# A change to a kernel

A Trainium2 kernel in raw Bass. Each change is traced through the code before it is run; then its result is given, and at the end why.

## The kernel

This version passes the check below. Parts that the changes do not touch are left out, as marked.

~~~python
from contextlib import ExitStack
import concourse.bass as bass
from concourse import mybir
from concourse.bass import IndirectOffsetOnAxis
F32 = mybir.dt.float32
I32 = mybir.dt.int32
BF16 = mybir.dt.bfloat16
ALU = mybir.AluOpType
ACT = mybir.ActivationFunctionType
AX = mybir.AxisListType
P = 128
N, FIN = 3125, 16
E = 103125
NB = -(-N // P)
# ... lines 15 to 30 left out
T = -(-E // (P * 8)) * 8
FULL = E // T
TAIL = E - FULL * T
W = 8
HID, L = 128, 4
NREL, NBAS, NTYPE = 90, 30, 8
J = 4
Q = T // J
KS = 32
# ... lines 40 to 49 left out
def gnn_kernel(nc, a, out):
    with ExitStack() as ctx:
        def sb(name, shape, dt=F32, st=None):
            return (st or ctx).enter_context(nc.sbuf_tensor(name, shape, dt))
        def dram(name, shape, dt=F32):
            return nc.dram_tensor(name, shape, dt, kind="Internal").ap()
        def sem(name):
            return ctx.enter_context(nc.semaphore(name))
# ... lines 58 to 71 left out
        v_chain, a_chain, p_chain = Chain("v_chain"), Chain("a_chain"), Chain("p_chain")
        sp_dma, pool_dma, act_dma = Chain("sp_dma"), Chain("pool_dma"), Chain("act_dma")
# ... lines 74 to 78 left out
        list_s = dram("list_by_src", [P * NT + T, W])
# ... lines 80 to 86 left out
        meet_at = dram("meet_at", [4, NIP], I32)
        meet_l2 = dram("meet_l2", [NIP // G, 2 * G], I32)
# ... lines 89 to 95 left out
        iota8 = sb("iota8", [P, NTYPE])
        x = sb("x", [P, NB, FIN])
        nodev = sb("nodev", [P, NB])
# ... lines 99 to 102 left out
        nrm_d = sb("nrm_d", [P, NB, NTYPE])
        nothing = sb("nothing", [P, 512], BF16)
        a_rows = sb("a_rows", [P, 2, FIN])
        a_cols = sb("a_cols", [FIN, 3])
        ps = ctx.enter_context(nc.psum_tensor("ps", [P, 8 * 512], F32))
        banks = [ps[:, 512 * i:512 * (i + 1)] for i in range(8)]
        def by_edge(dst, src, lo=0, hi=T):
            pairs, full16 = [], FULL // 16 * 16
            for p0, p1 in ((0, full16), (full16, FULL)):
                v = src[p0 * T:p1 * T]
                v = v.rearrange("(p t) -> p t", t=T) if len(src.shape) == 1 else v.rearrange("(p t) k -> p t k", t=T)
                pairs.append((dst[p0:p1], v[:, lo:hi]))
            n = min(hi, TAIL) - lo
            if n > 0:
                v = src[FULL * T + lo:FULL * T + lo + n]
# ... lines 118 to 130 stand in the diff
                    p_chain(pool, pool.memset(ident[:, :], 0.0))
                    p_chain(pool, pool.affine_select(out=ident[:, :], in_=ident[:, :], compare_op=ALU.not_equal,
                                                     fill=1.0, base=0, pattern=[[-1, P]], channel_multiplier=1))
                    kw = dict(allow_small_or_imprecise_dtypes=True)
                    p_chain(pool, pool.iota(iota_row[:, :], [[1, P]], base=0, channel_multiplier=0, **kw))
                    p_chain(pool, pool.iota(iota_p[:, :], [[0, 1]], base=0, channel_multiplier=1, **kw))
# ... lines 137 to 161 stand in the diff
                    v_chain(dve, dve.tensor_copy(a_rows[:, :, :], banks[0][:, 0:32].rearrange("p (k i) -> p k i", k=2)))
                    v_chain(dve, dve.tensor_copy(a_cols[:, :], banks[1][0:FIN, 0:3]))
                @block.tensor
                def _(pe):
                    pe.wait_ge(to_pe.sem, b_pe + 1)
                    pe.matmul(banks[0][:, 0:16], wab[:, 0, :], ws[:, :], start=True, stop=True)
                    pe.matmul(banks[0][:, 16:32], wab[:, 1, :], ws[:, :], start=True, stop=True)
                    pe.matmul(banks[1][0:FIN, 0:3], ws[:, :], wa[:, :], start=True, stop=True).then_inc(from_pe.sem, 1)
        n_b = sb("n_b", [P, NB])
        at_b = sb("at_b", [P, NB])
        nxt = sb("nxt", [P, 1])
        same = sb("same", [P, P])
        before = sb("before", [P, P])
        lower = sb("lower", [P, P])
        tri = sb("tri", [P, P])
        mine = sb("mine", [P, J, NB])
        with ExitStack() as st:
            rec = sb("rec", [P, T, W], F32, st)
            sbf = sb("sbf", [P, T], BF16, st)
# ... lines 181 to 193 stand in the diff
                padt = sb("padt", [P, NT // 8, W], F32, sa)
                iota_dump = sb("iota_dump", [P, T], F32, sa)
                s_row = sb("s_row", [P, P], F32, sa)
# ... lines 197 to 254 stand in the diff
                        v_chain(dve, dve.tensor_copy(p_int[:, 0:1], iota_p[:, :]))
                        v_chain(dve, dve.tensor_scalar(p_int[:, 1:2], p_int[:, 0:1], KS - 1, None, ALU.bitwise_and))
                        v_chain(dve, dve.tensor_scalar(p_int[:, 2:3], p_int[:, 0:1], KS.bit_length() - 1, None, ALU.arith_shift_right))
                        v_chain(dve, dve.tensor_copy(s_col[:, 0:2], p_int[:, 1:3]))
                        v_chain(dve, dve.tensor_scalar(s_col[:, 2:3], s_col[:, 1:2], 0.0, None, ALU.is_equal))
                        dve.wait_ge(s_rows, 1)
                        v_chain(dve, dve.tensor_scalar(same[:, :], s_row[:, :], s_col[:, 0:1], None, ALU.is_equal))
                        v_chain(dve, dve.tensor_scalar(before[:, :], j_row[:, :], s_col[:, 1:2], None, ALU.is_gt))
# ... lines 263 to 288 stand in the diff
            off = sb("off", [P, NB], F32, st)
            tot = sb("tot", [P, 2], F32, st)
            toti = sb("toti", [P, 1], I32, st)
            oht = sb("oht_p", [P, 2, 2 * P], F32, st)
            ohtb = sb("ohtb_p", [P, 2, 2 * P], BF16, st)
            apart = sb("apart", [P, 2, 2, J, P], BF16, st)
            eqm = sb("eqm", [P, 2, 2 * J, P], BF16, st)
            starts = sb("starts", [P, 2, 2, J, NB], F32, st)
            picked = sb("picked", [P, 2 * J, NB], F32, st)
            posf = sb("posf", [P, 2 * J], F32, st)
            posi = sb("posi", [P, 3, 2 * J], I32, st)
# ... lines 300 to 306 stand in the diff
            scattered = [sem("scattered0"), sem("scattered1")]
            upto_ex = upto[:, 0:NB * Q].rearrange("p (d q) -> p d q", d=NB)
            upto_in = upto[:, 1:1 + NB * Q].rearrange("p (d q) -> p d q", d=NB)
            ohd_f = ohd[:, :, :, :].rearrange("p q j d -> p (q j) d")
            HQ = Q // 2
            QB = 20
            CB = [(q, min(QB, Q - q)) for q in range(0, Q, QB)]
            NBT = Q // 2
            def batches(eng, step):
# ... lines 316 to 322 left out
            with nc.Block() as block:
                @block.gpsimd
                def _(pool):
                    def scatter(b, h, i, more):
                        pool.wait_ge(ring_ready, b + 1)
                        pool_gate(pool)
                        for c in range(2 * J):
                            pool.indirect_dma_start(list_s[:, :], IndirectOffsetOnAxis(ap=rpos[:, h, c:c + 1], axis=0),
                                                    ring[:, h, c, :], None).then_inc(scattered[h], 16)
                    batches(pool, scatter)
                    for h in range(2):
                        pool.wait_ge(scattered[h], (NBT + 1 - h) // 2 * 2 * J * 16)
                @block.tensor
                def _(pe):
                    for b, (q0, nq) in enumerate(CB):
                        if b >= 2:
                            pe.wait_ge(s_evd, 2 * (b - 1))
                            pe.wait_ge(s_eva, 2 * (b - 1))
# ... lines 341 to 347 stand in the diff
                                          ohd[:, q, :, :].rearrange("p j d -> p (j d)"), start=True, stop=True)
                        m.then_inc(s_cnt, 1)
                    pe.wait_ge(s_sum, 1)
                    pe.matmul(banks[5][:, 0:NB], same[:, :], cnt[:, :], start=True, stop=True)
                    pe.matmul(banks[5][:, NB:2 * NB], before[:, :], cnt[:, :], start=True, stop=True).then_inc(s_two, 1)
                    pe.wait_ge(s_sum, 2)
                    pe.matmul(banks[6][:, 0:1], lower[:, :], tot[:, 0:1], start=True, stop=True).then_inc(s_two, 1)
                    def turn(b, h):
                        if not isinstance(b, int) or b >= 2:
                            pe.wait_ge(r_cp, b - 1)
                        for i in range(2):
                            m = pe.transpose(banks[7 * h][:, 0:P].bitcast(BF16)[:, i * P:(i + 1) * P],
                                             ohs[:, bass.ds(2 * b + i, 1), :, :].rearrange("p q j s -> p (q j s)"), identb[:, :])
# ... lines 361 to 369 left out
                    def pairs(b, h):
# ... lines 371 to 373 left out
                        for i in range(2):
                            r = banks[5 + h][:, i * J * NB:(i + 1) * J * NB]
                            pe.matmul(r, oht[:, h, i * P:(i + 1) * P], starts[:, h, i, :, :].rearrange("p j d -> p (j d)"), start=True, stop=False)
                            for j in range(J):
                                m = pe.matmul(r[:, j * NB:(j + 1) * NB], eqm[:, h, i * J + j, :],
                                              ohd_f[:, bass.ds((2 * b + i) * J + j, 1), :].rearrange("p q d -> p (q d)"),
                                              start=False, stop=(j == J - 1))
# ... lines 381 to 391 left out
                def count_of(b, j):
                    q0, nq = CB[b]
                    n = -(-nq // 5)
                    src = ps[KS * j:KS * (j + 1), 2048 * (b % 2):2048 * (b % 2) + 512 * n].rearrange("p (k c) -> p k c", c=512)
                    w = min(5, nq)
                    src = src[:, :, 0:w * J * NB].rearrange("p k (q j d) -> p k q j d", q=w, j=J)[:, :, :, j, :].rearrange("p k q d -> p d k q")
                    return upto_in[KS * j:KS * (j + 1), :, q0:q0 + nq].rearrange("p d (k q) -> p d k q", k=n), src
                @block.scalar
                def _(act):
                    for b in range(len(CB)):
                        act.wait_ge(s_cnt, b + 1)
                        for j in (2, 3):
                            d, v = count_of(b, j)
                            act.activation(d, v, ACT.Copy).then_inc(s_eva, 1)
                    def step(b, h):
# ... lines 407 to 410 left out
                        act.activation(oht[:, h, :], got, ACT.Copy)
                        for j in range(J):
                            rows = slice(KS * j, KS * (j + 1))
                            act.activation(apart[rows, h, :, j, :], got[rows, :].rearrange("p (i e) -> p i e", i=2), ACT.Copy)
                        act.activation(ohtb[:, h, :], got, ACT.Copy).then_inc(r_cp, 1)
                    step(0, 0)
                    step(1, 1)
                    def later(b, h, i, more):
                        if more or b + 2 < NBT:
                            step(b + 2, h)
                    batches(act, later)
                @block.vector
                def _(dve):
                    v_chain(dve, dve.memset(upto[:, 0:1], 0.0))
                    v_chain(dve, dve.memset(apart[:, :, :, :, :], 0.0))
                    v_chain(dve, dve.tensor_copy(identb[:, :], ident[:, :]))
# ... lines 427 to 435 stand in the diff
                    for b in range(len(CB)):
                        dve.wait_ge(s_cnt, b + 1)
                        for j in (0, 1):
                            d, v = count_of(b, j)
                            dve.tensor_copy(d, v).then_inc(s_evd, 1)
                    dve.wait_ge(s_evd, 2 * len(CB))
                    dve.wait_ge(s_eva, 2 * len(CB))
                    v_chain(dve, dve.tensor_tensor_scan(upto[:, 1:1 + NB * Q], upto[:, 1:1 + NB * Q], upto[:, 1:1 + NB * Q], 0.0, ALU.add, ALU.bypass))
                    dve.tensor_tensor(cnt[:, :], upto_in[:, :, Q - 1], upto_ex[:, :, 0], ALU.subtract).then_inc(s_sum, 1)
# ... lines 445 to 447 left out
                    v_chain(dve, dve.tensor_scalar(tot[:, 0:1], tot[:, 0:1], float(P - 1), None, ALU.add))
# ... lines 449 to 458 left out
                    v_chain(dve, dve.tensor_scalar(tot[:, 1:2], banks[6][:, 0:1], float(P), None, ALU.mult))
                    v_chain(dve, dve.tensor_scalar(at_b[:, :], at_b[:, :], tot[:, 1:2], None, ALU.add))
                    v_chain(dve, dve.tensor_tensor(off[:, :], off[:, :], at_b[:, :], ALU.add))
                    v_chain(dve, dve.tensor_tensor(upto_ex[:, :, :], upto_ex[:, :, :], off[:, :, None].to_broadcast([P, NB, Q]), ALU.add))
                    def masked(b, h):
# ... lines 464 to 466 left out
                        dve.tensor_tensor(starts[:, h, :, :, :],
                                          upto_ex[:, :, bass.ds(2 * b, 2)].rearrange("p d q -> p q d")[:, :, None, :].to_broadcast([P, 2, J, NB]),
                                          mine[:, None, :, :].to_broadcast([P, 2, J, NB]), ALU.mult)
                        for i in range(2):
                            m = dve.tensor_tensor(eqm[:, h, J * i:J * (i + 1), :], banks[1 + 2 * h + i].rearrange("p (j e) -> p j e", j=J),
                                                  tri[:, None, :].to_broadcast([P, J, P]), ALU.mult)
                        m.then_inc(r_eqm, 1)
                    def place(b, h, i):
# ... lines 475 to 478 left out
                        then(dve.tensor_tensor(picked[:, :, :], banks[5 + h][:, 0:2 * J * NB].rearrange("p (c d) -> p c d", d=NB),
                                               ohd_f[:, bass.ds(2 * J * b, 2 * J), :], ALU.mult), 1)
# ... lines 481 to 485 left out
                        then(dve.scalar_tensor_tensor(posf[:, :], posi[:, 1, :], float(NT), posi[:, 2, :], ALU.mult, ALU.add), 5)
                        if not isinstance(b, int) or b >= 2:
                            dve.wait_ge(scattered[h], i * (2 * J * 16))
                        dve.tensor_copy(ring[:, h, :, :].rearrange("p (q j) w -> p q j w", j=J),
                                        rec[:, :, :].rearrange("p (j q) w -> p q j w", j=J)[:, bass.ds(2 * b, 2), :, :])
                        dve.tensor_tensor(rpos[:, h, :].rearrange("p (q j) -> p q j", j=J), posf[:, :].rearrange("p (q j) -> p q j", j=J),
                                          dump[:, :].rearrange("p (j q) -> p q j", j=J)[:, bass.ds(2 * b, 2), :], ALU.add).then_inc(ring_ready, 1)
# ... lines 493 to 498 left out
        col_p = sb("col_p", [P, NT], I32)
        loc_p = sb("loc_p", [P, NT])
        w_p = sb("w_p", [P, NT])
        at_p = sb("at_p", [1, G3, 4], I32)
        to_p = sb("to_p", [1, G3 // 2, 8], I32)
        rel_s = sb("rel_s", [P, NT], I32)
# ... lines 505 to 507 left out
        with ExitStack() as st:
# ... lines 509 to 513 left out
            li = sb("li", [P, 2, NT], I32, st)
# ... lines 515 to 524 left out
            bi = sb("bi", [32, 3, NB], I32, st)
# ... lines 526 to 532 left out
            mi = sb("mi", [P, 4, IC], I32, st)
            mf = sb("mf", [P, 5, IC], F32, st)
            meet = sb("meet", [P, 2, IC], F32, st)
            at_i = sb("at_i", [P, 4, IC], I32, st)
            l2_i = sb("l2_i", [P, IC // G, 2 * G], I32, st)
# ... lines 538 to 545 left out
            b_l, b_rows, b_cum, b_pre, b_meet, b_tm, b_const = (sem("b_" + n) for n in ("l", "rows", "cum", "pre", "meet", "tm", "const"))
# ... lines 547 to 552 left out
            with nc.Block() as block:
# ... lines 554 to 564 left out
                def _(sp):
# ... lines 566 to 568 left out
                    sp_dma(sp, sp.dma_start(bucket_rows.rearrange("r (s d) -> s r d", s=NB), bf[B0, 3:5, :]), 16)
                    sp.dma_start(cum_row[:, :], bucket_rows[0:1, :].to_broadcast([P, NB * NB])).then_inc(b_rows, 16)
                    sp.dma_start(v_row[:, :], bucket_rows[1:2, :].to_broadcast([P, NB * NB])).then_inc(b_rows, 16)
                    sp.wait_ge(b_meet, 1)
                    sp_dma(sp, sp.dma_start(meet_rows.rearrange("r (p c) -> p r c", p=P), meet[:, :, :]), 16)
                    sp.dma_start(t_row[:, :], meet_rows[0:1, 0:NIN].to_broadcast([P, NIN])).then_inc(b_tm, 16)
                    sp.dma_start(d_row[:, :], meet_rows[1:2, 0:NIN].to_broadcast([P, NIN])).then_inc(b_tm, 16)
# ... lines 576 to 623 left out
                def _(dve):
# ... lines 625 to 639 left out
                    v_chain(dve, dve.tensor_scalar(bf[B0, 0, :], bf[B0, 0, :], 2048.0, float(KS), ALU.add, ALU.mult))
# ... lines 641 to 646 left out
                    v_chain(dve, dve.tensor_scalar(blk_s[0:1, :], blkt[0:1, :], float(P), None, ALU.mult))
# ... lines 648 to 654 left out
                    for c in range(IC):
                        v_chain(dve, dve.scalar_tensor_tensor(junk[:, :], iota_k[:, :], kk[:, c:c + 1], v_row[:, :], ALU.is_equal, ALU.mult,
                                                              accum_out=vv[:, c:c + 1]))
                    v_chain(dve, dve.tensor_copy(mi[:, 0, :], vv[:, :]))
                    v_chain(dve, dve.tensor_scalar(mi[:, 1, :], mi[:, 0, :], KS - 1, None, ALU.bitwise_and))
                    v_chain(dve, dve.tensor_scalar(mi[:, 0, :], mi[:, 0, :], KS.bit_length() - 1, None, ALU.arith_shift_right))
                    v_chain(dve, dve.tensor_copy(mf[:, 0:2, :], mi[:, 0:2, :]))
                    v_chain(dve, dve.scalar_tensor_tensor(meet[:, 0, :], mf[:, 0, :], -2048.0, iv[:, :], ALU.add, ALU.add))
                    v_chain(dve, dve.tensor_scalar(mf[:, 2, :], vv[:, :], 0.0, FAR, ALU.is_equal, ALU.mult))
                    dve.scalar_tensor_tensor(meet[:, 1, :], mf[:, 1, :], float(P), mf[:, 2, :], ALU.mult, ALU.subtract).then_inc(b_meet, 1)
# ... lines 665 to 668 left out
                    v_chain(dve, dve.tensor_scalar(mf[:, 3, :], mf[:, 3, :], float(NB - 1), None, ALU.min))
# ... lines 670 to 674 left out
                    v_chain(dve, dve.tensor_scalar(at_i[:, 1, :], mf[:, 3, :], float(P), None, ALU.mult))
                    v_chain(dve, dve.scalar_tensor_tensor(at_i[:, 2, :], mf[:, 1, :], 56.0, mf[:, 4, :], ALU.mult, ALU.add))
                    v_chain(dve, dve.tensor_scalar(at_i[:, 3, :], mf[:, 1, :], float(P), None, ALU.mult))
                    v_chain(dve, dve.tensor_scalar(l2_i[:, :, G:2 * G], mf[:, 1, :].rearrange("p (g j) -> p g j", j=G), 32.0, None, ALU.mult))
                    v_chain(dve, dve.scalar_tensor_tensor(mf[:, 2, :], meet[:, 0, :], 0.0, mf[:, 2, :], ALU.max, ALU.add))
                    dve.tensor_scalar(l2_i[:, :, 0:G], mf[:, 2, :].rearrange("p (g j) -> p g j", j=G), float(NT2 - 1), None, ALU.min).then_inc(b_meet, 1)
# ... lines 681 to 687 left out
                    v_chain(dve, dve.tensor_scalar(li[:, 0, :], li[:, 1, :], NTYPE - 1, None, ALU.bitwise_and))
                    v_chain(dve, dve.tensor_copy(typ_s[:, :], li[:, 0, :]))
                    v_chain(dve, dve.tensor_scalar(rel_s[:, :], li[:, 1, :], NTYPE.bit_length() - 1, None, ALU.arith_shift_right))
# ... lines 691 to 697 left out
                    v_chain(dve, dve.scalar_tensor_tensor(blkt[:, :], blkt[:, :], float(P), loc_s[:, :], ALU.mult, ALU.add))
                    v_chain(dve, dve.scalar_tensor_tensor(rel_s[:, :], blkt[:, :], float(NREL), rel_s[:, :], ALU.mult, ALU.add))
                    dve.wait_ge(b_tm, 32)
                    for c in range(8):
                        dve.tensor_scalar(sel[0:C8, c, :], t_row[0:C8, :], tcol[0:C8, c:c + 1], None, ALU.is_equal).then_inc(b_sel, 1)
# ... lines 703 to 718 left out
            ci = sb("ci", [P, 3, 8], I32, st)
# ... lines 720 to 725 left out
            with nc.Block() as block:
# ... lines 727 to 747 left out
                def _(act):
                    rows = rowbuf[0:C8, :, :, :].rearrange("t k c p -> t c k p")
                    act.activation(ea12[0:C8, :, 0, :, :], rows, ACT.Copy).then_inc(c_ea, 1)
                    act.wait_ge(c_free, 1)
                    act.activation(ea12[0:C8, :, 1, :, :], rows, ACT.Copy).then_inc(c_ea, 1)
                    act.wait_ge(c_free, 2)
                    act.activation(ea12[0:C8, :, 2, :, :], rows, ACT.Copy).then_inc(c_ea, 1)
# ... lines 755 to 785 left out
                def _(dve):
# ... lines 787 to 793 left out
                    rows = rowbuf[0:C8, :, :, :].rearrange("t k c p -> t c k p")
                    then(dve.tensor_scalar(blkc[0:C8, 1, :], low, float((NB - 1) * P), None, ALU.min))
# ... lines 796 to 802 left out
                    then(dve.scalar_tensor_tensor(mine_a, rank, float(NA), single, ALU.is_lt, ALU.mult))
                    then(dve.tensor_scalar(rank, rank, float(NA), None, ALU.min))
# ... lines 805 to 823 left out
                    for c in range(8):
                        dve.tensor_scalar(perm[0:C8, c, :], iota_n[0:C8, :], pos_a[:, c:c + 1], None, ALU.is_equal).then_inc(c_pos, 1)
# ... lines 826 to 833 left out
                    for q in range(2):
                        dve.wait_ge(c_ea, q + 1)
                        dve.tensor_tensor(rows, rows, ea12[0:C8, :, q, :, :], ALU.subtract).then_inc(c_free, 1)
                    for i in range(2):
# ... lines 838 to 841 left out
                        dve.tensor_scalar(col_p[:, at], banks[5][:, 0:HN], float(NP - 1), None, ALU.min)
# ... lines 843 to 879 left out
        def edge_pass(mode, table, wide, width):
# ... lines 881 to 898 left out
            with ExitStack() as st:
                from_at = sb(f"from_at{turn}", [1, NIN], I32, st)
                to_at = sb(f"to_at{turn}", [1, NIN], I32, st)
# ... lines 902 to 905 left out
                oh8 = sb(f"oh8_i{turn}", [P, U, M, NTYPE], F32, st)
                rhs = sb(f"rhs_i{turn}", [P, U, M, stride], dt, st)
                with nc.Block() as block:
                    @block.sync
                    def _(sp):
                        sp.dma_start(from_at[:, :], meet_at[(1 if fourth else 0):(2 if fourth else 1), 0:NIN]).then_inc(i_at, 16)
                        sp.dma_start(to_at[:, :], meet_at[(3 if masked else 2):(4 if masked else 3), 0:NIN]).then_inc(i_at, 16)
                        def fetch(k, h):
# ... lines 914 to 916 left out
                            sp.dma_start(places[:, h, :], place_i[0:1, bass.ds(n * M * P, M * P)].to_broadcast([P, M * P])).then_inc(i_pl[h], 16)
# ... lines 918 to 973 left out
                    def _(act):
                        act.wait_ge(i_at, 32 * (turn + 1))
                        def take(k, h):
# ... lines 977 to 980 left out
                            act.activation(rhs[:, h, :, 0:48], got_at(h).rearrange("p (j f) -> p j f", j=M), ACT.Copy).then_inc(i_rhs, 1)
                        def copy(k, h):
# ... lines 983 to 988 left out
                            for j in range(own, M):
                                if fourth:
                                    m = act.activation(near[:, h, j, :].rearrange("p (q f) -> p q f", q=3), table[:, :, bass.ds(at[j], P)], ACT.Copy)
                                else:
                                    m = act.activation(near[:, h, j, :], table[:, bass.ds(at[j if masked else j - own], 48)], ACT.Copy)
# ... lines 994 to 1002 left out
                    def _(dve):
                        def build(k, h):
# ... lines 1005 to 1010 left out
                            dve.tensor_scalar(oht[:, h, :], places[:, h, :], iota_p[:, 0:1], None, ALU.is_equal)
                            if mode != "second":
                                o8 = oh8[:, h, :, :] if masked else rhs[:, h, :, 48:56]
                                dve.tensor_tensor(o8, iota8[:, None, :].to_broadcast([P, M, NTYPE]),
                                                  typ_i[:, bass.ds(n * M, M)][:, :, None].to_broadcast([P, M, NTYPE]), ALU.is_equal)
                            dve.tensor_tensor(ohi[:, h, :, :], iota_row[:, None, :].to_broadcast([P, M, P]),
                                              dst_i[:, bass.ds(n * M, M)][:, :, None].to_broadcast([P, M, P]), ALU.is_equal).then_inc(i_oh, 1)
                        def mask(k, h):
# ... lines 1019 to 1021 left out
                            f = P // NTYPE
                            o8 = oh8[:, h, :, :, None].to_broadcast([P, M, NTYPE, f])
                            got = (got_at(h).rearrange("p (j f) -> p j f", j=M)[:, :, None, :].to_broadcast([P, M, NTYPE, f]) if third else
                                   got_at(h).rearrange("p (j r f) -> p j r f", j=M, r=NTYPE))
                            dve.tensor_tensor(rhs[:, h, :, :].rearrange("p j (r f) -> p j r f", r=NTYPE), got, o8, ALU.mult).then_inc(i_rhs, 1)
# ... lines 1027 to 1035 left out
        def split(dve, parts, src, tmp_):
            hi, mid, lo = parts
            v_chain(dve, dve.tensor_copy(hi, src))
            v_chain(dve, dve.tensor_tensor(tmp_, src, hi, ALU.subtract))
            v_chain(dve, dve.tensor_copy(mid, tmp_))
            v_chain(dve, dve.tensor_tensor(tmp_, tmp_, mid, ALU.subtract))
            v_chain(dve, dve.tensor_copy(lo, tmp_))
# ... lines 1043 to 1047 left out
        def message_pass():
            with ExitStack() as st:
                idx = sb("idx_m", [P, U, G], I32, st)
# ... lines 1051 to 1054 left out
                at_m = sb("at_m", [1, NIN * 2], I32, st)
                with nc.Block() as block:
# ... lines 1057 to 1088 left out
                    def _(act):
                        def indices(k, h):
# ... lines 1091 to 1094 left out
                            act.activation(idx[:, h, :], rel_s[:, bass.ds((k * U + h) * G, G)], ACT.Copy).then_inc(d_idx, 1)
                        def step(k, h):
# ... lines 1097 to 1102 left out
                            act.activation(rhs[:, bass.ds(n * G, G), 16:32], got[:, h, :, 0:16], ACT.Copy)
                            act.wait_ge(d_part, n + 1)
                            for j in range(G):
                                m = act.activation(rhs[:, bass.ds(n * G + j, 1), 0:16].rearrange("p t f -> p (t f)"), got[:, h, j, 0:16], ACT.Copy,
                                                   scale=gate[:, h, j:j + 1])
# ... lines 1108 to 1112 left out
                    def _(dve):
                        def build(k, h):
# ... lines 1115 to 1117 left out
                            dve.tensor_tensor(ohi[:, h, :, :], iota_row[:, None, :].to_broadcast([P, G, P]),
                                              dst_i[:, bass.ds(n * G, G)][:, :, None].to_broadcast([P, G, P]), ALU.is_equal).then_inc(d_ohi, 1)
# ... lines 1120 to 1168 left out
        def row(t, f=FIN):
            return t[:, None, :].to_broadcast([P, NB, f])
        def each(t, f=FIN):
            return t[:, :, None].to_broadcast([P, NB, f])
# ... lines 1173 to 1186 left out
        def load(pairs):
            with nc.Block() as block:
                @block.sync
                def _(sp):
                    with nc.allow_non_contiguous_dma(reason="small weights"):
                        for d, s_ in pairs:
                            sp.dma_start(d, s_).then_inc(sp_dma.sem, 16)
                            sp_dma.n += 16
                    sp.wait_ge(sp_dma.sem, sp_dma.n)
        def save(pairs):
            load(pairs)
        def column(v):
            return v.rearrange("(p a) -> p a", a=1)
        def spread(v, n):
            return v.rearrange("(a n) -> a n", a=1).to_broadcast([P, n])
        with ExitStack() as st:
# ... lines 1203 to 1210 left out
            hT = sb("hT", [FIN, NP], F32, st)
            h1T = sb("h1T", [FIN, NP], F32, st)
            load([(w1a[:, :], a["L0_gnn_w1a"]), (w1b[:, :], a["L0_gnn_w1b"]), (w2a[:, :], a["L0_gnn_w2a"]),
                  (w2b[:, :], a["L0_gnn_w2b"]), (b1a[:, :], column(a["L0_gnn_b1a"])), (b2a[:, :], column(a["L0_gnn_b2a"])),
                  (b1b[:, :], spread(a["L0_gnn_b1b"], 16)), (b2b[:, :], spread(a["L0_gnn_b2b"], 16)),
                  (eps[:, 0:1], a["L0_gnn_eps1"].to_broadcast([P, 1])), (eps[:, 1:2], a["L0_gnn_eps2"].to_broadcast([P, 1]))])
            for layer, (wa_, ba_, wb_, bb_) in enumerate(((w1a, b1a, w1b, b1b), (w2a, b2a, w2b, b2b))):
                h_in = x if layer == 0 else h
                with nc.Block() as block:
# ... lines 1220 to 1225 stand in the diff
                with nc.Block() as block:
                    @block.vector
                    def _(dve):
                        for k, b, n in HB:
                            if layer == 0:
                                v_chain(dve, dve.tensor_scalar(nrm_d[:, b:b + n, :], summed(k, n)[:, :, 48:56], 1.0, None, ALU.max))
                            v_chain(dve, dve.scalar_tensor_tensor(agg[:, b:b + n, :], h_in[:, b:b + n, :], eps[:, layer:layer + 1],
                                                                  summed(k, n)[:, :, 0:16], ALU.mult, ALU.add))
                            for q in (1, 2):
                                v_chain(dve, dve.tensor_tensor(agg[:, b:b + n, :], agg[:, b:b + n, :], summed(k, n)[:, :, 16 * q:16 * q + 16], ALU.add))
# ... lines 1236 to 1274 left out
        def edge_mlp(layer, we36, w2, b1, b2):
# ... lines 1276 to 1285 left out
            with ExitStack() as st:
                qidx = sb(f"qidx{layer}", [P, U3, M3], I32, st)
# ... lines 1288 to 1299 left out
                with nc.Block() as block:
# ... lines 1301 to 1313 left out
                    def _(sp):
                        def fetch(k, h):
# ... lines 1316 to 1320 left out
                            sp.dma_start(places[:, h:h + 2, :].rearrange("p g e -> p (g e)"),
                                         place_p[bass.ds(n * M3, 2 * M3), :].rearrange("(a t) p -> a (t p)", a=1).to_broadcast([P, 2 * GW])).then_inc(m_pl[q], 16)
                            sp.dma_start(nears[:, h:h + 2, :],
                                         near_p[bass.ds(n * M3, 2 * M3), :].rearrange("(a g j) p -> a g j p", a=1, j=M3)[:, :, 2, :].to_broadcast([P, 2, P])).then_inc(m_pl[q], 16)
# ... lines 1325 to 1433 left out
                    def _(dve):
# ... lines 1435 to 1440 left out
                        def seed(k, h):
                            n = k * U3 + h
                            dve.wait_ge(m_h2, g0 + n + 1)
                            dve.tensor_copy(z2.rearrange("p (j f) -> p j f", j=M3), b2[:, None, :].to_broadcast([P, M3, HID])).then_inc(m_seed, 1)
                        def build(k, h):
# ... lines 1446 to 1451 left out
                            if h % 4 != 3:
                                dve.tensor_scalar(ohn[:, h, :], nears[:, h, :], iota_p[:, 0:1], None, ALU.is_equal)
                            dve.tensor_scalar(oht[:, h, :], places[:, h, :], iota_p[:, 0:1], None, ALU.is_equal).then_inc(m_oht, 1)
                        def build_m(k, h):
# ... lines 1456 to 1458 left out
                            for j in range(M3):
                                t = n * M3 + j
                                m = dve.tensor_scalar(ohm[:, h % 2, j, :], iota_row[:, :], loc_p[:, bass.ds(t, 1)],
                                                      w_p[:, bass.ds(t, 1)], ALU.is_equal, ALU.mult)
# ... lines 1463 to 1474 left out
                        dve.tensor_copy(z2.rearrange("p (j f) -> p j f", j=M3), b2[:, None, :].to_broadcast([P, M3, HID])).then_inc(m_seed, 1)
# ... lines 1476 to 1479 left out
        with ExitStack() as st:
# ... lines 1481 to 1505 left out
            with nc.Block() as block:
                @block.vector
                def _(dve):
                    v_chain(dve, dve.memset(maskT[:, :], 0.0))
                    for q, (lo, hi) in enumerate(((0, 12), (12, 24), (24, 36))):
                        v_chain(dve, dve.tensor_scalar(part36[:, 0:1], iota_p[0:36, :], float(lo), None, ALU.is_ge))
                        v_chain(dve, dve.tensor_scalar(part36[:, 1:2], iota_p[0:36, :], float(hi), None, ALU.is_lt))
                        v_chain(dve, dve.tensor_tensor(third[:, q:q + 1], part36[:, 0:1], part36[:, 1:2], ALU.mult))
            ew1, nw1 = a["L1_gnn_edge_w1"], a["L1_gnn_node_w1"]
            load([(maskT[:, 0:N], a["node_vec1"].rearrange("n a -> a n").to_broadcast([P, N])),
# ... lines 1516 to 1525 left out
            u_sum_v, u_sum_a, u_one, u_mid, u_two, u_new, u_pq, u_hi, u_rest, u_split = (
                Signal("u_" + n) for n in ("sum_v", "sum_a", "one", "mid", "two", "new", "pq", "hi", "rest", "split"))
            def chunk_blocks(c):
                return range(4 * c, min(4 * c + 4, NB))
            def update(layer):
# ... lines 1531 to 1542 left out
                with nc.Block() as block:
# ... lines 1544 to 1588 left out
                    def _(act):
                        if not first:
                            for i in (1, 3, 5):
                                act.activation(aggT[:, 512 * i:512 * i + 512], banks[i], ACT.Copy).then_inc(u_sum_a.sem, 1)
# ... lines 1593 to 1599 left out
                        def leave(b):
# ... lines 1601 to 1603 left out
                            act.activation(p_out[:, b % 4, 0, :], pq_bank(b)[:, 0:HID], ACT.Copy)
                            act.activation(q_out[:, b % 4, :], pq_bank(b)[:, HID:2 * HID], ACT.Copy).then_inc(u_hi.sem, 1)
# ... lines 1606 to 1635 left out
                    def _(pool):
                        def mine_of(q):
                            return third[:, q:q + 1].to_broadcast([36, L * HID])
                        if first:
                            p_chain(pool, pool.tensor_copy(we_part[:, :], we[:, :]))
                            p_chain(pool, pool.tensor_tensor(we36[:, :], we_part[:, :], mine_of(0), ALU.mult))
                            for q in (1, 2):
                                p_chain(pool, pool.tensor_tensor(we[:, :], we[:, :], we_part[:, :], ALU.subtract))
                                p_chain(pool, pool.tensor_copy(we_part[:, :], we[:, :]))
                                p_chain(pool, pool.tensor_tensor(we_mine[:, :], we_part[:, :], mine_of(q), ALU.mult))
# ... lines 1646 to 1756 left out
        with ExitStack() as st:
# ... lines 1758 to 1837 left out
            full = (N // P) * P
# ... lines 1839 to 1857 left out
~~~

## The check

Each version is built for the chip and then run in the instruction-level simulator with its race detector on. The run must end, and the outputs must be finite and agree with the reference within bounds. A version can fail by a data race, a semaphore race, a deadlock, NaN or inf, wrong values, a read of memory that it has not written, or a refusal by the build. The simulator fills memory that was never written with NaN and refuses most reads of bytes that still belong to an earlier tile. The race detector takes semaphore waits and drains, with what follows from them, as order. Queue order serves between TensorE's matmuls and transposes, except in the row-tile case below; on another engine it does not order a compute instruction's write after an earlier compute instruction's read, whatever the distance. It also counts as data races, when nothing orders them, two engines on one PSUM bank and 32-partition quadrant, reads included; two matmuls from different row tiles of one tiling mode into one bank and quadrant; and two Pool instructions in which different Q7 cores both read or both write the same 16 partitions, the cores being counted from each operand's start partition. A wait on an engine's compute instruction covers its earlier compute instructions. Most reads of SBUF or PSUM bytes last written under another tensor's name are refused, padding included.

## Change 1, to the kernel above

~~~diff
--- before.py
+++ after.py
@@ -118,13 +118,14 @@
                 v = v.rearrange("(p t) -> p t", p=1) if len(src.shape) == 1 else v.rearrange("(p t) k -> p t k", p=1)
                 pairs.append((dst[FULL:FULL + 1, 0:n], v))
             return pairs
+        s_x = sem("s_x")
         with ExitStack() as st:
             ws = sb("ws", [FIN, FIN], F32, st)
             wa = sb("wa", [FIN, 3], F32, st)
             wab = sb("wab", [FIN, 2, P], F32, st)
             ones16 = sb("ones16", [FIN, P], F32, st)
             b_pe, b_fpe = to_pe.base(1), from_pe.base(1)
-            s_init = sem("s_init")
+            s_init, s_wsa = sem("s_init"), sem("s_wsa")
             with nc.Block() as block:
                 @block.gpsimd
                 def _(pool):
@@ -137,25 +138,24 @@
                     p_chain(pool, pool.iota(iota8[:, :], [[1, NTYPE]], base=0, channel_multiplier=0, **kw))
                 @block.sync
                 def _(sp):
-                    sp.wait_ge(s_init, 1)
                     with nc.allow_non_contiguous_dma(reason="small weights"):
-                        sp_dma(sp, sp.dma_start(ws[:, :], a["L2_gnn_Ws"]), 16)
-                        sp_dma(sp, sp.dma_start(wa[:, :], a["L2_gnn_Wa"].rearrange("a (k o) -> o (a k)", k=3)), 16)
+                        sp.dma_start(ws[:, :], a["L2_gnn_Ws"]).then_inc(s_wsa, 16)
+                        sp.dma_start(wa[:, :], a["L2_gnn_Wa"].rearrange("a (k o) -> o (a k)", k=3)).then_inc(s_wsa, 16)
                         full = (N // P) * P
-                        sp_dma(sp, sp.dma_start(x[:, 0:N // P, :], a["x"][0:full, :].rearrange("(b p) f -> p b f", p=P)), 16)
-                        sp_dma(sp, sp.dma_start(x[0:N - full, NB - 1, :], a["x"][full:N, :]), 16)
+                        sp.wait_ge(s_init, 1)
+                        sp.dma_start(x[:, 0:N // P, :], a["x"][0:full, :].rearrange("(b p) f -> p b f", p=P)).then_inc(s_x, 16)
+                        sp.dma_start(x[0:N - full, NB - 1, :], a["x"][full:N, :]).then_inc(s_x, 16)
                         nv = a["node_vec1"].rearrange("n a -> (n a)")
-                        sp_dma(sp, sp.dma_start(nodev[:, 0:N // P], nv[0:full].rearrange("(b p) -> p b", p=P)), 16)
-                        sp_dma(sp, sp.dma_start(nodev[0:N - full, NB - 1:NB], nv[full:N].rearrange("(p a) -> p a", a=1)), 16)
-                n_dma = sp_dma.n
+                        sp.dma_start(nodev[:, 0:N // P], nv[0:full].rearrange("(b p) -> p b", p=P)).then_inc(s_x, 16)
+                        sp.dma_start(nodev[0:N - full, NB - 1:NB], nv[full:N].rearrange("(p a) -> p a", a=1)).then_inc(s_x, 16)
                 @block.vector
                 def _(dve):
                     v_chain(dve, dve.memset(x[:, :, :], 0.0))
+                    dve.memset(nodev[:, :], 0.0).then_inc(s_init, 1)
                     v_chain(dve, dve.memset(nothing[:, :], 0.0))
                     v_chain(dve, dve.memset(epst[:, :], EPS))
                     v_chain(dve, dve.memset(ones16[:, :], 1.0))
-                    dve.memset(nodev[:, :], 0.0).then_inc(s_init, 1)
-                    dve.wait_ge(sp_dma.sem, n_dma)
+                    dve.wait_ge(s_wsa, 32)
                     v_chain(dve, dve.tensor_scalar(wab[:, 0, :], ones16[:, :], wa[:, 1:2], None, ALU.mult))
                     dve.tensor_scalar(wab[:, 1, :], ones16[:, :], wa[:, 2:3], None, ALU.mult).then_inc(to_pe.sem, 1)
                     dve.wait_ge(from_pe.sem, b_fpe + 1)
@@ -181,13 +181,13 @@
             dbf = sb("dbf", [P, T], BF16, st)
             dump = sb("dump", [P, T], F32, st)
             iota_b = sb("iota_b", [P, KS], BF16, st)
+            ohs = sb("ohs", [P, Q, J, KS], BF16, st)
             with ExitStack() as sa:
                 srct = sb("srct", [P, T], I32, sa)
                 dstt = sb("dstt", [P, T], I32, sa)
                 t8 = sb("t8", [P, T], I32, sa)
                 t90 = sb("t90", [P, T], I32, sa)
                 ti = sb("ti", [P, T], I32, sa)
-                tk = sb("tk", [P, T], I32, sa)
                 ew = sb("ew", [P, T], F32, sa)
                 ea4 = sb("ea4", [P, T, 4], F32, sa)
                 ea16 = sb("ea16", [P, T, FIN], F32, sa)
@@ -197,58 +197,69 @@
                 j_row = sb("j_row", [P, P], F32, sa)
                 p_int = sb("p_int", [P, 3], I32, sa)
                 s_col = sb("s_col", [P, 3], F32, sa)
-                s_pad, s_load, s_ew, s_fill, s_rows = sem("s_pad"), sem("s_load"), sem("s_ew"), sem("s_fill"), sem("s_rows")
+                s_pad, s_load, s_type, s_ew, s_fill, s_rows = (sem("s_" + n) for n in ("pad", "load", "type", "ew", "fill", "rows"))
+                s_tails, s_tails4, s_tails16 = (sem("s_" + n) for n in ("tails", "tails4", "tails16"))
+                s_pack, s_times = sem("s_pack"), sem("s_times")
                 s_ea = [sem(f"s_ea{q}") for q in range(4)]
                 TQ = T // 4
                 with nc.Block() as block:
                     @block.gpsimd
                     def _(pool):
                         kw = dict(allow_small_or_imprecise_dtypes=True)
+                        pool.memset(ea16[P - 32:P, TAIL:T, :], 0.0).then_inc(s_tails16, 1)
                         p_chain(pool, pool.iota(s_row[:, :], [[0, J], [1, KS]], base=0, channel_multiplier=0, **kw))
                         p_chain(pool, pool.iota(j_row[:, :], [[1, J], [0, KS]], base=0, channel_multiplier=0, **kw))
                         p_chain(pool, pool.memset(tri[:, :], 1.0))
                         p_chain(pool, pool.affine_select(out=tri[:, :], in_=tri[:, :], compare_op=ALU.is_gt, fill=0.0,
                                                          base=0, pattern=[[1, P]], channel_multiplier=-1))
                         pool.iota(iota_dump[:, :], [[1, T]], base=P * NT, channel_multiplier=0, **kw).then_inc(s_rows, 1)
-                        for q in (2, 3):
+                        for k, q in ((0, 2), (1, 0)):
                             lo, hi = q * TQ, (q + 1) * TQ
-                            pool.wait_ge(s_ea[q], 16 * len(by_edge(ea16, a["edge_attr_16"], lo, hi)))
-                            p_chain(pool, pool.tensor_tensor(ea16[:, lo:hi, :], ea16[:, lo:hi, :],
-                                                             a_rows[:, 0:1, :].to_broadcast([P, TQ, FIN]), ALU.mult))
+                            pool.wait_ge(s_times, k + 1)
                             for m in (8, 4, 2):
                                 p_chain(pool, pool.tensor_tensor(ea16[:, lo:hi, 0:m], ea16[:, lo:hi, 0:m], ea16[:, lo:hi, m:2 * m], ALU.add))
                             p_chain(pool, pool.tensor_tensor(rec[:, lo:hi, 7], ea16[:, lo:hi, 0], ea16[:, lo:hi, 1], ALU.add))
                     @block.sync
                     def _(sp):
-                        sp.wait_ge(s_pad, 1)
+                        sp.wait_ge(s_tails, 4)
                         with nc.allow_non_contiguous_dma(reason="records"):
                             for t, v in ((srct, a["src"]), (dstt, a["dst"]), (t8, a["edge_type_8"]), (t90, a["edge_type_90"])):
                                 for d, v_ in by_edge(t, v):
-                                    sp.dma_start(d, v_).then_inc(s_load, 16)
+                                    sp.dma_start(d, v_).then_inc(s_load if t in (srct, dstt) else s_type, 16)
+                            sp.wait_ge(s_tails16, 1)
                             for q in (2, 0, 3, 1):
                                 for d, v_ in by_edge(ea16[:, q * TQ:(q + 1) * TQ, :], a["edge_attr_16"], q * TQ, (q + 1) * TQ):
                                     sp.dma_start(d, v_).then_inc(s_ea[q], 16)
                     @block.scalar
                     def _(act):
-                        act.wait_ge(s_pad, 1)
+                        act.wait_ge(s_tails4, 2)
                         with nc.allow_non_contiguous_dma(reason="records"):
                             for t, v in ((ew, a["edge_weight1"].rearrange("e a -> (e a)")), (ea4, a["edge_attr_4"])):
                                 for d, v_ in by_edge(t, v):
                                     act.dma_start(d, v_).then_inc(s_ew, 16)
+                            act.wait_ge(s_pad, 1)
                             view = list_s[0:P * NT, :].rearrange("(p t) w -> p t w", p=P)
                             for c in range(8):
                                 act.dma_start(view[:, c * (NT // 8):(c + 1) * (NT // 8), :], padt[:, :, :]).then_inc(s_fill, 16)
+                        act.wait_ge(s_load, 2 * 3 * 16)
+                        act.activation(rec[:, :, 1], dstt[:, :], ACT.Copy).then_inc(s_pack, 1)
+                        act.wait_ge(s_ew, 2 * 3 * 16)
+                        act.activation(rec[:, :, 2], ew[:, :], ACT.Copy).then_inc(s_pack, 1)
+                        act.activation(rec[:, :, 3:7], ea4[:, :, :], ACT.Copy).then_inc(s_pack, 1)
+                        for q in (2, 0, 3, 1):
+                            lo, hi = q * TQ, (q + 1) * TQ
+                            act.wait_ge(s_ea[q], 16 * len(by_edge(ea16, a["edge_attr_16"], lo, hi)))
+                            for f in range(FIN):
+                                m = act.activation(ea16[:, lo:hi, f], ea16[:, lo:hi, f], ACT.Copy, scale=a_rows[:, 0, f:f + 1])
+                            m.then_inc(s_times, 1)
                         act.wait_ge(s_fill, 128)
                     @block.vector
                     def _(dve):
                         lastp = slice(P - 32, P)
-                        v_chain(dve, dve.memset(srct[lastp, TAIL:T], 1 << 20))
-                        v_chain(dve, dve.memset(dstt[lastp, TAIL:T], 1 << 20))
-                        v_chain(dve, dve.memset(t8[lastp, TAIL:T], 0))
-                        v_chain(dve, dve.memset(t90[lastp, TAIL:T], 0))
-                        v_chain(dve, dve.memset(ew[lastp, TAIL:T], 0.0))
-                        v_chain(dve, dve.memset(ea4[lastp, TAIL:T, :], 0.0))
-                        v_chain(dve, dve.memset(ea16[lastp, TAIL:T, :], 0.0))
+                        for t, none in ((srct, 1 << 20), (dstt, 1 << 20), (t8, 0), (t90, 0)):
+                            dve.memset(t[lastp, TAIL:T], none).then_inc(s_tails, 1)
+                        dve.memset(ew[lastp, TAIL:T], 0.0).then_inc(s_tails4, 1)
+                        dve.memset(ea4[lastp, TAIL:T, :], 0.0).then_inc(s_tails4, 1)
                         v_chain(dve, dve.memset(padt[:, :, :], 0.0))
                         dve.memset(padt[:, :, 1:2], FAR).then_inc(s_pad, 1)
                         v_chain(dve, dve.tensor_copy(iota_b[:, :], iota_row[:, 0:KS]))
@@ -263,26 +274,25 @@
                         v_chain(dve, dve.tensor_tensor(before[:, :], before[:, :], same[:, :], ALU.mult))
                         v_chain(dve, dve.tensor_scalar(mine[:, :, :], j_row[:, :].rearrange("p (j s) -> p j s", j=J)[:, :, 0:NB], s_col[:, 1:2], None, ALU.is_equal))
                         v_chain(dve, dve.tensor_scalar(lower[:, :], s_row[:, :], s_col[:, 0:1], s_col[:, 2:3], ALU.is_gt, ALU.mult))
-                        dve.wait_ge(s_load, 4 * 3 * 16)
+                        dve.wait_ge(s_load, 2 * 3 * 16)
                         v_chain(dve, dve.tensor_scalar(ti[:, :], srct[:, :], 7, None, ALU.arith_shift_right))
                         v_chain(dve, dve.tensor_copy(sbf[:, :], ti[:, :]))
                         v_chain(dve, dve.tensor_scalar(ti[:, :], dstt[:, :], 7, None, ALU.arith_shift_right))
                         v_chain(dve, dve.tensor_copy(dbf[:, :], ti[:, :]))
+                        for j in range(J):
+                            dve.tensor_tensor(ohs[:, :, j, :], iota_b[:, None, :].to_broadcast([P, Q, KS]),
+                                              sbf[:, j * Q:(j + 1) * Q][:, :, None].to_broadcast([P, Q, KS]), ALU.is_equal)
                         v_chain(dve, dve.tensor_scalar(ti[:, :], srct[:, :], P - 1, None, ALU.bitwise_and))
-                        v_chain(dve, dve.scalar_tensor_tensor(tk[:, :], t90[:, :], float(NTYPE), t8[:, :], ALU.mult, ALU.add))
-                        v_chain(dve, dve.scalar_tensor_tensor(rec[:, :, 0], tk[:, :], float(P), ti[:, :], ALU.mult, ALU.add))
-                        v_chain(dve, dve.tensor_copy(rec[:, :, 1], dstt[:, :]))
+                        dve.wait_ge(s_type, 2 * 3 * 16)
+                        v_chain(dve, dve.scalar_tensor_tensor(t8[:, :], t90[:, :], float(NTYPE), t8[:, :], ALU.mult, ALU.add))
+                        v_chain(dve, dve.scalar_tensor_tensor(rec[:, :, 0], t8[:, :], float(P), ti[:, :], ALU.mult, ALU.add))
+                        dve.wait_ge(s_rows, 1)
                         v_chain(dve, dve.scalar_tensor_tensor(dump[:, :], srct[:, :], float(1 << 20), iota_dump[:, :], ALU.is_ge, ALU.mult))
-                        dve.wait_ge(s_ew, 2 * 3 * 16)
-                        v_chain(dve, dve.tensor_copy(rec[:, :, 2], ew[:, :]))
-                        v_chain(dve, dve.tensor_copy(rec[:, :, 3:7], ea4[:, :, :]))
-                        for q in (0, 1):
+                        for k, q in ((2, 3), (3, 1)):
                             lo, hi = q * TQ, (q + 1) * TQ
-                            dve.wait_ge(s_ea[q], 16 * len(by_edge(ea16, a["edge_attr_16"], lo, hi)))
-                            v_chain(dve, dve.tensor_tensor(ea16[:, lo:hi, :], ea16[:, lo:hi, :],
-                                                           a_rows[:, 0:1, :].to_broadcast([P, TQ, FIN]), ALU.mult))
+                            dve.wait_ge(s_times, k + 1)
                             v_chain(dve, dve.tensor_reduce(rec[:, lo:hi, 7], ea16[:, lo:hi, :], AX.X, ALU.add))
-            ohs = sb("ohs", [P, Q, J, KS], BF16, st)
+                        dve.wait_ge(s_pack, 3)
             ohd = sb("ohd", [P, Q, J, NB], BF16, st)
             upto = sb("upto", [P, 1 + NB * Q], F32, st)
             cnt = sb("cnt", [P, NB], F32, st)
@@ -300,7 +310,7 @@
             identb = sb("identb", [P, P], BF16, st)
             ring = sb("ring", [P, 2, 2 * J, W], F32, st)
             rpos = sb("rpos", [P, 2, 2 * J], I32, st)
-            s_ohs, s_ohd, s_cnt, s_evd, s_eva = (sem("s_" + n) for n in ("ohs", "ohd", "cnt", "evd", "eva"))
+            s_ohd, s_cnt, s_evd, s_eva = (sem("s_" + n) for n in ("ohd", "cnt", "evd", "eva"))
             s_sum, s_two = sem("s_sum"), sem("s_two")
             r_tr, r_cp, r_eq, r_eqm, r_pair, r_sel, r_place, ring_ready = (
                 sem("r_" + n) for n in ("tr", "cp", "eq", "eqm", "pair", "sel", "place", "ready"))
@@ -341,7 +351,6 @@
                         for i in range(nq):
                             q = q0 + i
                             if q % HQ == 0:
-                                pe.wait_ge(s_ohs, J * (q // HQ + 1))
                                 pe.wait_ge(s_ohd, J * (q // HQ + 1))
                             m = pe.matmul(banks[4 * (b % 2) + i // 5][:, i % 5 * J * NB:(i % 5 + 1) * J * NB],
                                           ohs[:, q, :, :].rearrange("p j s -> p (j s)"),
@@ -427,9 +436,6 @@
                     for hf in range(2):
                         for j in range(J):
                             lo = hf * HQ
-                            dve.tensor_tensor(ohs[:, lo:lo + HQ, j, :], iota_b[:, None, :].to_broadcast([P, HQ, KS]),
-                                              sbf[:, j * Q + lo:j * Q + lo + HQ][:, :, None].to_broadcast([P, HQ, KS]),
-                                              ALU.is_equal).then_inc(s_ohs, 1)
                             dve.tensor_tensor(ohd[:, lo:lo + HQ, j, :], iota_b[:, None, 0:NB].to_broadcast([P, HQ, NB]),
                                               dbf[:, j * Q + lo:j * Q + lo + HQ][:, :, None].to_broadcast([P, HQ, NB]),
                                               ALU.is_equal).then_inc(s_ohd, 1)
@@ -1220,6 +1226,7 @@
                     @block.vector
                     def _(dve):
                         if layer == 0:
+                            dve.wait_ge(s_x, 64)
                             v_chain(dve, dve.tensor_scalar(eps[:, :], eps[:, :], 1.0, None, ALU.add))
                         split(dve, [x3[:, :, q, :] for q in range(3)], h_in[:, :, :], tmp[:, :, :])
                 edge_pass("first" if layer == 0 else "second", x3[:, :, :, :].rearrange("p b q f -> p (b q f)"), 48, 56 if layer == 0 else 48)
~~~

### Trace

1. The diff, hunk by hunk.
- Hunk 1: adds `s_x` and `s_wsa`.
- Hunk 2: weight loads go on `s_wsa`; `x`, `nodev` loads go on `s_x` behind `s_init`; the `nodev` memset moves up; DVE waits `s_wsa >= 32`.
- Hunk 3: `ohs` is allocated before the `sa` tensors; `tk` is removed.
- Hunk 4: new `s_type`, `s_tails`, `s_tails4`, `s_tails16`, `s_pack`, `s_times`; the `ea16` tail memset moves to Pool; ACT writes `rec[:, :, 1:7]` and scales `ea16`; DVE tail memsets lose `v_chain`.
- Hunk 5: DVE builds `ohs` here, reuses `t8` for `tk`, reduces quarters 3 and 1, waits `s_pack >= 3`.
- Hunks 6 to 8: `s_ohs`, its PE wait and the old `ohs` build go.
- Hunk 9: `dve.wait_ge(s_x, 64)` before the first `split`.

2. Constants. T = ceil(103125/1024)·8 = 808. FULL = 127, TAIL = 103125 − 127·808 = 509. Q = TQ = 202, NB = 25. `by_edge` over the full range gives partitions 0:112, 112:127 and the tail row: 3 DMAs, which matches the old `4 * 3 * 16`.

3. First block. Are the `x` loads behind the `x` memset? The increment of `s_init` rides on the `nodev` memset, which follows the `x` memset on DVE, and a wait covers earlier instructions. `ws` and `wa` have no memset, and `s_wsa >= 32` is the total of both DMAs. PE reaches `ws` through `to_pe`. Four DMAs on `s_x` give 64, the only value waited on. The first printed read of `x` is `split` with `h_in = x`, behind that wait; some other readers of `x` and `nodev` are left out. Nothing fails in the printed lines.

4. Tail memsets against loads. `t[96:128, 509:808]` overlaps the loads into partitions 96 to 126. Four increments meet `sp.wait_ge(s_tails, 4)`, two meet `act.wait_ge(s_tails4, 2)`. Pool's memset of `ea16[96:128, 509:808, :]` raises `s_tails16`, waited before all `ea16` loads; the next Pool instruction writes `s_row`, other bytes. `padt` is covered by `act.wait_ge(s_pad, 1)` before the fill. Each overlap has its wait.

5. Load counts. `s_load`: two tensors × 3 × 16 = 96; `s_type` 96; `s_ew` 96. Every wait is at the full total. The test `t in (srct, dstt)` meets `==` for `t8` and `t90`; what the handle's `==` does is not printed. `s_ea`: q=2 has lo 404, hi 606, n = 105, three DMAs; q=3 has lo 606, n negative, two DMAs; q=0 and q=1 have three. The wait uses the same `by_edge` length.

6. ACT work. `rec[:, :, 1]` from int32 `dstt` waits on `s_load`; columns 2 and 3:7 wait on `s_ew`. DVE writes column 0 and columns 7, Pool column 7 of other quarters: disjoint bytes. The 16 activations per quarter touch different `f`, in place, with `scale=a_rows[:, 0, f:f + 1]`, a per-partition fp32 pointer, the same form as `scale=gate[...]` which the Trainium skill, "ScalarE: Activation LUTs", allows as a `[128,1]` scale. `s_times` reaches 1, 2, 3, 4 for q = 2, 0, 3, 1. Pool waits 1 for q=2 and 2 for q=0; DVE waits 3 for q=3 and 4 for q=1. The pairing is right, with one incrementing engine. The product and sum equal the old broadcast multiply.

7. `t8` in place and `dump`. `t8 = t90·8 + t8` has identical input and output patterns, follows `s_type >= 96`, and is chained into the `rec[:, :, 0]` write. The extra `s_rows >= 1` wait repeats an earlier one. Harmless.

8. The `ohs` build, neighbours on DVE. Its reads are `sbf` and `iota_b`, both written by chained instructions before it. The four `tensor_tensor` write disjoint `j` slices and carry no increment. Does the following `tensor_scalar(ti, srct, ...)` overwrite `ti` under a reader? The last reader is `tensor_copy(dbf, ti)`, chained. The body of `Chain` is left out; its use between dependent instructions marks it as increment then wait. The `ohs` writes precede later chained DVE instructions, so waits on those cover them. PE waits `s_ohd` before its first matmul, on a later DVE instruction, so dropping `s_ohs` leaves `ohs` ordered. Values equal the two old halves joined.

9. SBUF space while `sa` is live, bytes per partition. `ohs` now coexists with `sa`: 202·4·32·2 = 51712.
- `st`: `rec` 25856, `sbf` 1616, `dbf` 1616, `dump` 3232, `iota_b` 64, `ohs` 51712: 84096.
- `sa`: five int32 rows 16160, `ew` 3232, `ea4` 12928, `ea16` 51712, `iota_dump` 3232, `s_row` and `j_row` 1024, small 24: 88312, plus `padt` at (NT/8)·32 bytes.
- NT is left out; it is at least 808, and padding 25 blocks to multiples of 128 suggests about 832, giving roughly 3300.
- Printed outer tensors: `x` 1600, `nothing` 1024, `nrm_d` 800, four P×P 2048, `mine` 400, `ident` and `iota_row` 1024, small ones: about 7500.
The sum is near 183 000 bytes against about 212 992 usable. Some outer tensors are left out; the margin is about 29 KB.

10. Address reuse after the move. `ohd`, `upto` and the rest now start where `srct` began instead of 51712 bytes higher. `ohd` covers 40400 bytes over the int32 rows, `ew`, `ea4` and the start of `ea16`. Are the last accesses to those ordered before the next block's writes? DVE reads end in chained instructions; ACT's reads of `dstt`, `ew`, `ea4` are covered by `dve.wait_ge(s_pack, 3)` and `s_times >= 4`; Pool's are chained on Pool. Pool-to-DVE order and the fill of `list_s` rest on the block end, whose behaviour is not printed; the old layout had the same Pool accesses to `ea16` under reused space. Each reused tensor is written under its own name in unchanged code.

11. `x` loads in flight past the first block. They write ctx-level tensors, not reused space, and read only inputs. `sp_dma.n` drops by 96 together with its increments, so later `load` waits stay consistent.

12. Deadlock. SP waits on DVE's and Pool's first instructions; ACT waits on `s_tails4`, `s_pad`, then DMAs; DVE waits on `s_rows`, raised before Pool's `s_times` waits; ACT never waits on Pool's or DVE's late work. The waits form no cycle.

13. Weighing. No printed line shows a fault. The riskiest new access is PE's read of `ohs` without `s_ohs`, closed by `pe.wait_ge(s_ohd, J * (q // HQ + 1))`; next is the deferred read of `x`, closed by `dve.wait_ge(s_x, 64)`. Residual risks are an unseen earlier reader of `x` or `nodev`, the builder's handling of the handle comparison or the scaled Copy, and SBUF space. The forecast is that the version passes.

Verdict before the run: it passes the check (chance of passing: 69 in 100).

### Result

The version failed with a data race.

~~~text
RaceCondition: Serialization hazard (Pool instruction with Q7 core 0 writing SBUF partitions 96-111 then Pool instruction with Q7 core 6 writing SBUF partitions 96-111): the earlier instruction is Pool instruction #11 and engine Pool is only synchronized with Pool instructions through #10 when the current instruction issues; two Q7 cores both reading, or both writing, the same 16 SBUF partitions at the same time can corrupt data and hang the Pool engine (seen on trn2 hardware). Make the Pool engine wait for the earlier instruction's completion before it issues the current one.
Earlier instruction:
I-117 :  PL Memset out=[dt.float32@ea16_set+1249232:[[12928, 32], [1, 4784]]] mode=Const constant=0  update:S[s_tails16]++1
Current instruction:
I-118 :  PL Iota out=[dt.float32@s_row_set:[[128, 128], [1, 128]]] pattern=[[0, 4], [1, 32]] base=0 channel_multiplier=0  update:S[p_chain]++1
~~~

## Trying a fix

The message pairs two adjacent Pool instructions. The earlier, #11 (I-117), is `pool.memset(ea16[P - 32:P, TAIL:T, :], 0.0)`. It starts at partition 96, so its Q7 core 0 writes partitions 96-111. The current one, I-118, is the iota into `s_row[:, :]`. It starts at partition 0, so its core 6 writes the same partitions. Step 4 cleared the pair because the bytes differ, but this hazard goes by core and partition group. The increment on `s_tails16` is awaited only by SP, and Pool is synchronized only through #10. The change set this off by moving the memset from `v_chain` on DVE to Pool with no wait. Pool needs a wait on that increment before the iota. Waiting there keeps the memset on Pool and `s_tails16` for SP. The other printed Pool instructions of this block start at partition 0, so they need no such wait between them.

~~~diff
--- before.py
+++ after.py
@@ -208,4 +208,5 @@
                         kw = dict(allow_small_or_imprecise_dtypes=True)
                         pool.memset(ea16[P - 32:P, TAIL:T, :], 0.0).then_inc(s_tails16, 1)
+                        pool.wait_ge(s_tails16, 1)
                         p_chain(pool, pool.iota(s_row[:, :], [[0, J], [1, KS]], base=0, channel_multiplier=0, **kw))
                         p_chain(pool, pool.iota(j_row[:, :], [[1, J], [0, KS]], base=0, channel_multiplier=0, **kw))
~~~

The wait orders the iota after the completed memset, and later Pool instructions follow it. The count is one increment, met by the memset already issued, so neither Pool nor SP can deadlock on it; no SBUF space or value changes. The remaining risk is a fault that this one hid: an unseen early reader of `x` or `nodev`, or the unchained `ohs` writes and the interleaved columns of `rec`. The printed waits cover those that can be seen, so a pass is likely. Chance of passing: 82 in 100.

The patched version passed the check.

The run confirms that one Pool wait clears the race, and the check found no second fault behind it. No chip run of the patched version is shown. The patch cures the fault. It gives up only the overlap between the memset and the first iota on the Q7 cores. Every hunk of the change stays.

## Why change 1 failed

The check counts Q7 cores from each operand's start partition, and with no wait or drain that orders them it counts two Pool instructions in which different cores both read, or both write, the same 16 partitions as a race, whatever the bytes. The rule stands in the check's own text.

In the passing kernel this memset ran on DVE, and the iota was the block's first Pool instruction.

The message reports possible corruption and hangs from this pattern on trn2 hardware, so a chip is likely harmed; no chip run is shown. The Trainium skill, "GPSIMD Engine Reference", agrees that consecutive Pool instructions are no barrier between cores.

The trace in hindsight. Step 4 reached the pair and closed it wrongly: "the next Pool instruction writes `s_row`, other bytes". It assumed that disjoint bytes clear two Pool instructions. The printed slices `ea16[P - 32:P, ...]` and `s_row[:, :]`, with the missing `p_chain`, were enough to decide it. Step 13 therefore named the wrong riskiest access, and its sentence "No printed line shows a fault" is false: both Pool lines are printed in the diff.

The DMA and semaphore counts and the byte sums of step 9 recount correctly. The estimate of about 832 for NT cannot be recounted, because NT is not printed. Two smaller statements do not hold as written. Step 6 says "The product and sum equal the old broadcast multiply". That holds only up to fp32 rounding: quarter 0 moved from `tensor_reduce` to the pairwise adds and quarter 3 moved the other way, so the order of their additions changed. Step 10 says that the old layout had "the same Pool accesses to `ea16`". Pool worked on quarters 2 and 3 before and works on quarters 2 and 0 now, besides the new memset. Neither caused the failure. The trace named no second fault, and the patched version showed none.

To carry over. When a change adds a Pool instruction whose operand starts at a partition other than 0, work out which Q7 core touches each 16-partition group in it and in its Pool neighbours, counting from each operand's start partition. Disjoint bytes do not clear the pair; Pool itself must be ordered after the earlier instruction's completion, by a wait or an explicit drain.
